# A change to a kernel

A Trainium2 kernel in raw Bass. Each change is traced through the code before it is run; then its result is given, and at the end why.

## The inputs

From the reference program:

~~~python
kernel_name = 'mk_seq_postln_d1_jaxref_r4_80aa3b'
~~~

The reference program's inputs, by name, type and shape:

~~~text
L0_attn_x: float32 [8, 512, 256]
L0_attn_ln1_w: float32 [256]
L0_attn_ln1_b: float32 [256]
L0_attn_Wqk: float32 [64, 256]
L0_attn_bqk: float32 [64]
L0_attn_Wv: float32 [512, 256]
L0_attn_bv: float32 [512]
L0_attn_Wg: float32 [512, 256]
L0_attn_bg: float32 [512]
L0_attn_Wo: float32 [256, 512]
L0_attn_bo: float32 [256]
L0_attn_ln2_w: float32 [256]
L0_attn_ln2_b: float32 [256]
L0_attn_gamma: float32 [4, 64]
L0_attn_beta: float32 [4, 64]
L0_attn_pos_emb: float32 [65]
L0_ffn_Wfc_s: float32 [256, 1024]
L0_ffn_bfc_s: float32 [1024]
L0_ffn_Wproj_s: float32 [1024, 256]
L0_ffn_bproj_s: float32 [256]
L0_ffn_Wr: float32 [256, 8]
L0_ffn_Wfc: float32 [8, 256, 1024]
L0_ffn_bfc: float32 [8, 1024]
L0_ffn_Wproj: float32 [8, 1024, 256]
L0_ffn_bproj: float32 [8, 256]
~~~

## The kernel

This version passes the check below. Parts that the changes do not touch are left out, as marked.

~~~python
from contextlib import ExitStack
import numpy as np
import concourse.bass as bass
from concourse import mybir
F32 = mybir.dt.float32
F32R = mybir.dt.float32r
BF16 = mybir.dt.bfloat16
I32 = mybir.dt.int32
U32 = mybir.dt.uint32
ALU = mybir.AluOpType
ACT = mybir.ActivationFunctionType
AX = mybir.AxisListType.X
P = 128
B, T, D = 8, 512, 256
N = B * T
QK = 64
E = 512
G = 64
MAX_REL = 32
HID = 1024
NE = 8
KD = D // P
KE = E // P
KH = HID // P
TT = T // P
NT = N // P
S = 512
ST = S // P
# ... lines 29 to 35 stand in the diff
ROUTED = BIG + SMALL
assert ROUTED % 2 == 0
SLOTS = UNITS * HS
# ... lines 39 to 44 left out
def is_int(n):
    return isinstance(n, int)
# ... lines 47 to 52 left out
def need(engine, sem, n):
    if not is_int(n) or n > 0:
        engine.wait_ge(sem, n)
class Links:
    def __init__(self, engine, sem):
        self.engine, self.sem, self.base, self.k, self.loop = engine, sem, 0, 0, None
# ... lines 59 to 64 left out
    def at(self, base):
        self.base, self.k = base, 0
# ... lines 67 to 91 left out
def build(nc, a, out):
    ctx = ExitStack()
    def sem(name):
        return ctx.enter_context(nc.semaphore(name))
    XHL = nc.dram_tensor("x1_parts", (B, P, 2 * KD * T), F32, kind="Internal").ap()
    X1D = nc.dram_tensor("x1_rows", (N, D), F32, kind="Internal").ap()
    XS = nc.dram_tensor("slot_rows", (SLOTS, ROW), F32, kind="Internal").ap()
    YY = nc.dram_tensor("expert_results", (2 * N, D), F32, kind="Internal").ap()
    with ctx:
        keep = lambda n, s, t: ctx.enter_context(nc.sbuf_tensor("k_" + n, s, t))
        ident = keep("ident", [P, P], F32)
        ones2 = keep("ones2", [2, P], F32R)
# ... lines 104 to 106 left out
        SHW = 1 - FIRST % 2
        wfc1 = [keep(f"wfc1{p}", [P, KD, HID], F32R) for p in "hl"]
        wpj1 = [keep(f"wpj1{p}", [P, KH, D], F32R) for p in "hl"]
        bfc = [keep(f"bfc{i}", [P, KH], F32) for i in range(2)]
# ... lines 111 to 117 stand in the diff
        experts(nc, a, out, locals())
# ... lines 119 to 125 stand in the diff
        sb = lambda n, s, t=F32: ctx.enter_context(nc.sbuf_tensor("s_" + n, s, t))
        sem = lambda n: ctx.enter_context(nc.semaphore(n))
        pair = lambda n, s: [sb(n + p, s, F32R) for p in "hl"]
# ... lines 129 to 131 left out
        bias = sb("bias", [P, G])
        ln2 = sb("ln2", [P, 2, D])
        wr = sb("wr", [P, KD, NE])
        wqk, wv, wg, wo = (pair(n, s) for n, s in (("wqk", [P, 2, KD, P]), ("wv", [P, KD, E]),
# ... lines 136 to 144 left out
        xT = sb("xT", [P, KD, T])
        v = sb("v", [P, TT, E])
        qk = sb("qk", [P, 2, T])
        qkr = sb("qkr", [P, 2, T])
        heads = sb("heads", [P, 2, T])
        kT = sb("kT", [P, TT, P])
        att = sb("att", [P, TT, P])
# ... lines 152 to 158 stand in the diff
        x1T = sb("x1T", [P, KD, T])
        x1h, x1l = pair("x1", [P, KD, T])
# ... lines 161 to 163 left out
        half = sb("half", [P, 2 * TT], I32)
        raw = wstage[:, :, :].rearrange("p a n -> p (a n)")
# ... lines 166 to 171 stand in the diff
        ld_w = [sem(f"{n}_loaded") for n in ("wv", "wqk", "wg", "wo")]
        ld_x, ld_r = sem("x_loaded"), sem("residual_loaded")
        ld_s = sem("shared_weights_loaded")
        filled = sem("slots_emptied")
        wh_rd, wl_rd, split_s = sem("weights_hi_ready"), sem("weights_lo_ready"), sem("shared_weights_split")
# ... lines 177 to 179 left out
        o_mm, o_ev, g_mm, g_ev = (sem(n) for n in ("o_product", "o_evacuated", "gate_product", "gate_ready"))
# ... lines 181 to 186 left out
        x1h_rd, x1l_rd, sh_st, x1_st = (sem(n) for n in ("x1h_ready", "x1l_ready", "parts_stored", "x1_stored"))
        tab_rd, z_scaled = sem("tables_ready"), sem("z_scaled")
        block = ctx.enter_context(nc.Block())
        x_view = a["x"].rearrange("(b t p) d -> b p t d", b=B, p=P)
        x1_view = X1D.rearrange("(b t p) d -> b p t d", b=B, p=P)
        EMPTYINGS = B - 2
        EMPTY_ROWS = SLOTS // P // EMPTYINGS
# ... lines 194 to 209 left out
        def _(sp):
            sp.dma_start(x_in[:, :, :], bidx(x_view, 0)).then_inc(ld_x, 16)
            def load(done, *pairs):
                for dst, src in pairs:
                    sp.dma_start(dst, src).then_inc(done, 16)
# ... lines 215 to 223 left out
            load(ld_c, (ln2[:, :, :], a["ln2"]), (wr[:, :, :], a["wr"]), (empty[:, :], a["empty"]),
                 (bfc[SHW][:, :], a["bfc"][NE]), (bpj_raw[SHW][:, :], a["bproj"][NE]))
# ... lines 226 to 233 stand in the diff
                c = b - 2
                if last:
                    sp.wait_ge(x1_rd, c + 1)
                    sp.dma_start(bidx(x1_view, c), x1[:, :, :]).then_inc(x1_st, 16)
# ... lines 238 to 244 left out
                if last:
                    dst = XHL[bass.ds(c, 1)].rearrange("b p n -> (b p) n")
                    sp.wait_ge(x1h_rd, 2 * c + 2)
                    sp.dma_start(dst[:, 0:KD * T], x1h[:, :, :].bitcast(F32).rearrange("p k n -> p (k n)")).then_inc(sh_st, 16)
                    sp.wait_ge(x1l_rd, 2 * c + 2)
                    sp.dma_start(dst[:, KD * T:], x1l[:, :, :].bitcast(F32).rearrange("p k n -> p (k n)")).then_inc(sh_st, 16)
                if is_int(b) and b == 0:
                    sp.wait_ge(ld_c, 16 * CONSTS)
                if not is_int(b) or b < EMPTYINGS:
                    dst = XS.rearrange("(q p r) w -> q p r w", p=P, r=EMPTY_ROWS)[bass.ds(b, 1)].rearrange("q p r w -> (q p) r w")
                    sp.dma_start(dst, empty[:, :].rearrange("p (o w) -> p o w", o=1).to_broadcast([P, EMPTY_ROWS, ROW])).then_inc(filled, 16)
                if is_int(b) and b == 0:
# ... lines 257 to 267 stand in the diff
        @block.gpsimd
        def _(pool):
            nc.gpsimd.memset(lgT[:, :], 0.0)
            nc.gpsimd.memset(att[:, :, :], 0.0).then_inc(tab_rd, 1)
            pool.wait_ge(ld_s, 16)
            for c in range(2):
                w = (wfc1, wpj1)[c]
                src = wstage[:, c, :].rearrange("p (k n) -> p k n", k=w[0].shape[1])
                nc.gpsimd.tensor_scalar(w[0][:, :, :], src, 1.0, 0.0, ALU.mult, ALU.add).then_inc(split_s, 1)
                pool.wait_ge(split_s, 2 * c + 1)
                nc.gpsimd.tensor_tensor(w[1][:, :, :], src, w[0][:, :, :].bitcast(F32), ALU.subtract).then_inc(split_s, 1)
# ... lines 279 to 293 left out
            pool.wait_ge(split_s, 4)
        @block.scalar
        def _(act):
            copy = lambda o, i: nc.scalar.activation(o, i, ACT.Copy)
            def weights_hi(n):
                act.wait_ge(ld_w[n], 16)
                copy(weights[n][0][:], raws[n]).then_inc(wh_rd, 1)
            def x_transposed(b):
                for c in range(KD):
                    act.wait_ge(xT_mm, 2 * b + c + 1)
                    nc.scalar.activation(xT[:, c, :], bank[(7, 0)[c]][:, :], ACT.Identity, scale=vec[:, L1W + c:L1W + c + 1],
                                         bias=vec[:, L1B + c:L1B + c + 1]).then_inc(xT_ev, 1)
# ... lines 306 to 313 stand in the diff
                    act.wait_ge(kT_mm, b + 1)
                    copy(kT[:, :, :].rearrange("p t (o n) -> p t o n", o=2),
                         bank[4][:, :].rearrange("p (t o n) -> p t o n", t=TT, o=2)[:, :, 1:2, :].to_broadcast([P, TT, 2, QK])).then_inc(kT_ev, 1)
                if main:
# ... lines 318 to 323 stand in the diff
                if main:
                    for s in range(2):
                        act.wait_ge(q_mm, 2 * b + s + 1)
                        need(act, qkr_rd, 2 * (b - 1) + s + 1)
                        nc.scalar.activation(qk[:, s, :], bank[4 + s][:, :], ACT.Silu,
                                             bias=vec[:, BQK + s:BQK + s + 1]).then_inc(q_ev, 1)
                    if is_int(b) and b == 0:
                        for m in range(KE):
                            act.wait_ge(g_mm, 4 * b + m + 1)
                            nc.scalar.activation(u[:, m, :], bank[m][:, :], ACT.Silu,
                                                 bias=vec[:, BG + m:BG + m + 1]).then_inc(g_ev, 1)
                        keys()
                    else:
                        keys()
                        for m in range(KE):
                            act.wait_ge(g_mm, 4 * b + m + 1)
                            nc.scalar.activation(u[:, m, :], bank[m][:, :], ACT.Silu,
                                                 bias=vec[:, BG + m:BG + m + 1]).then_inc(g_ev, 1)
                    act.wait_ge(kv_mm, b + 1)
                    nc.scalar.activation(kvh[:, :], bank[6][:, :], ACT.Copy, scale=1.0 / T).then_inc(kv_ev, 1)
# ... lines 344 to 349 stand in the diff
                        need(act, x1l_rd, 2 * (c - 1) + k + 1)
                        copy(x1T[:, k, :], bank[4 + k][:, :]).then_inc(x1T_ev, 1)
                    need(act, sh_st, 32 * c)
                    for k in range(KD):
                        act.wait_ge(x1T_ev, 2 * c + k + 1)
                        copy(x1h[:, k, :], x1T[:, k, :]).then_inc(x1h_rd, 1)
                if main:
# ... lines 357 to 365 stand in the diff
            for n in (1, 2, 3):
                weights_hi(n)
            steps(act, step, end=B + 3)
        @block.vector
        def _(dve):
            link = Links(dve, dve_own)
            tt = nc.vector.tensor_tensor
# ... lines 373 to 389 left out
            def xT_rest(b):
                for c in range(KD):
                    dve.wait_ge(xTh_rd, 2 * b + c + 1)
                    tt(xTl[:, c, :], xT[:, c, :], xTh[:, c, :].bitcast(F32), ALU.subtract).then_inc(xTl_rd, 1)
            def two_rows(dst, src, n, before=0):
                need(dve, tab_rd, before)
                link(nc.vector.tensor_copy(row_h[:, 0:n], src))
# ... lines 397 to 404 stand in the diff
                        dve.wait_ge(o_ev, 4 * B)
                        link(tt(z[:, :, :], z[:, :, :], ln2[:, 0:1, :].to_broadcast([P, TT, D]), ALU.mult))
                        dve.wait_ge(res_rd, B)
                        tt(z[:, :, :], z[:, :, :], x_res[:, :, :], ALU.add).then_inc(res_used, 1)
                    dve.wait_ge(res_used, c + 1)
                    stats([z[:, t, :] for t in range(TT)], TT)
# ... lines 411 to 423 stand in the diff
                        last_i = tt(qkr[:, s, :], qk[:, s, :], rope[:, s, :], ALU.mult)
                        last_i.then_inc(qkr_rd, 1)
# ... lines 426 to 431 left out
                if o:
                    yo = [bank[6 + t // 2][:, t % 2 * D:t % 2 * D + D] for t in range(TT)]
                    stats(yo, TT, lambda t: t % 2 or dve.wait_ge(o_mm, 2 * (b - 1) + t // 2 + 1))
# ... lines 435 to 459 left out
                def x1_rest():
                    for k in range(KD):
                        dve.wait_ge(x1h_rd, 2 * c + k + 1)
                        tt(x1l[:, k, :], x1T[:, k, :], x1h[:, k, :].bitcast(F32), ALU.subtract).then_inc(x1l_rd, 1)
                def rest(m):
                    dve.wait_ge(uh_rd, 4 * b + m + 1)
                    tt(ul[:, m, :], u[:, m, :], uh[:, m, :].bitcast(F32), ALU.subtract).then_inc(ul_rd, 1)
                if main:
                    for m in range(KE):
                        dve.wait_ge(u_mm, 4 * b + m + 1)
                        tt(u[:, m, :], u[:, m, :], bank[1 + m][:, :], ALU.mult).then_inc(u_ml, 1)
                        if m:
                            rest(m - 1)
                        elif last:
# ... lines 474 to 480 stand in the diff
            x_normed(0)
            def weights_lo(n):
                dve.wait_ge(wh_rd, n + 1)
                tt(weights[n][1][:], raws[n], weights[n][0][:].bitcast(F32), ALU.subtract).then_inc(wl_rd, 1)
# ... lines 485 to 513 left out
        def _(pe):
            mm, tr = nc.tensor.matmul, nc.tensor.transpose
            def three(o, wh, wl, xh, xl, start, stop):
                mm(o, wh, xl, start=start, stop=False)
                mm(o, wl, xh, start=False, stop=False)
                return mm(o, wh, xh, start=False, stop=stop)
            def transposes(src, banks, done):
                for c in range(KD):
# ... lines 522 to 531 stand in the diff
                    pe.wait_ge(xTh_rd, 2 * b + 2)
                    pe.wait_ge(xTl_rd, 2 * b + 2)
                    for t in range(TT):
                        if t:
                            need(pe, u_ml, 4 * (b - 1) + t)
                        cols = slice(t * P, (t + 1) * P)
                        mm(bank[t][:, :], ones2[:, :], bv2[:, :], start=True, stop=False)
                        for k in range(KD):
                            last_i = three(bank[t][:, :], xTh[:, k, cols], xTl[:, k, cols], wv[0][:, k, :], wv[1][:, k, :],
                                           False, k == KD - 1)
                        last_i.then_inc(v_mm, 1)
                if not is_int(b) or b >= 3:
                    pe.wait_ge(lt_ev, b - 2)
                    for t in range(TT):
                        last_i = tr(bank[7][:, t * P:(t + 1) * P], lgT[:, t * P:(t + 1) * P], ident[:, :])
# ... lines 547 to 584 left out
                def gate():
                    if at(0):
                        pe.wait_ge(wl_rd, 3)
                    for m in range(KE):
                        pe.wait_ge(v_ev, 4 * b + m + 1)
                        rows = slice(m * P, (m + 1) * P)
                        for k in range(KD):
                            last_i = three(bank[m][:, :], wg[0][:, k, rows], wg[1][:, k, rows], xTh[:, k, :], xTl[:, k, :],
                                           k == 0, k == KD - 1)
                        last_i.then_inc(g_mm, 1)
                if main:
# ... lines 596 to 599 left out
                    for t in range(TT):
                        last_i = mm(bank[6][:, :], kT[:, t, :], v[:, t, :], start=t == 0, stop=t == TT - 1)
                    last_i.then_inc(kv_mm, 1)
                if ahead:
                    pe.wait_ge(xn_ready, b + 2)
                    need(pe, o_ev, 4 * b)
                    pe.wait_ge(g_ev, 4 * b + 1)
# ... lines 607 to 612 stand in the diff
                        pe.wait_ge(x1T_ev, 2 * c)
                    transposes(x1, (4, 5), x1T_mm)
                if main:
                    pe.wait_ge(kvl_rd, b + 1)
                    pe.wait_ge(lq_rd, 16 * b + 16)
                    for m in range(KE):
# ... lines 619 to 622 left out
                        rows = slice(m * P, (m + 1) * P)
                        out = bank[1 + m]
                        mm(out[:, :], kvh[:, rows], lq[:, :], start=True, stop=False)
                        mm(out[:, :], kvl[QK:P, rows], lq[QK:P, :], start=False, stop=False)
                        for t in range(TT):
# ... lines 628 to 633 stand in the diff
                    pe.wait_ge(x1l_rd, 2 * c + 2)
                    if ahead:
                        pe.wait_ge(xT_ev, 2 * (b + 1) + 1)
                    if at(B):
                        pe.wait_ge(o_ev, 4 * B)
                    if at(B + 1):
                        pe.wait_ge(lg_ev, c)
# ... lines 641 to 646 stand in the diff
            pe.wait_ge(tab_rd, 2)
            steps(pe, step, end=B + 3)
STEP_LINKS = 33
SMALL_LINKS = 3
BLOCK_LINKS = 11
# ... lines 652 to 658 stand in the diff
        sem = lambda n: ctx.enter_context(nc.semaphore(n))
        SHW = shared["SHW"]
        wfc = [[sb(f"wfc0{p}", [P, KD, HID], F32R) for p in "hl"]]
        wpj = [[sb(f"wpj0{p}", [P, KH, D], F32R) for p in "hl"]]
        wfc.insert(SHW, wfc1)
# ... lines 664 to 670 stand in the diff
        hh = [sb(f"hh{i}", [P, S], F32R) for i in range(RING)]
        hl = [sb(f"hl{i}", [P, S], F32R) for i in range(RING)]
        y = sb("y", [P, ST, D])
        dest = [sb(f"dest{i}", [P, ST], I32) for i in range(2)]
# ... lines 675 to 689 left out
        trib = sb("trib", [P, 2, P], BF16)
        st = sb("mst", [P, 2 * TT, 6])
# ... lines 692 to 706 stand in the diff
        meta_rd = sem("slots_meta_ready")
        acc_rd = sem("acc_ready")
# ... lines 709 to 715 left out
        x1_view = X1D.rearrange("(t p) d -> p t d", p=P)
# ... lines 717 to 737 left out
        AFTER = [(-1, 1), (-1, 3), (-1, 4), (-1, 6), (-1, 7), (0, 1), (0, 3), (0, 4), (0, 5), (0, 6)]
        SUMS = {(LATE[-1] + n, j): piece for (n, j), piece in zip(AFTER, PIECES)}
# ... lines 740 to 746 stand in the diff
            blocks_fn(FIRST + 1, side(1), WITH_T, 0, r=1, r_next=2)
            for first, rounds, small in ((2, (BIG - 3) // 2, False), (BIG + 1, (SMALL - 3) // 2, True)):
# ... lines 749 to 757 left out
        def _(sp):
            def parts(n, i):
# ... lines 760 to 769 stand in the diff
                parts(n, n % 2)
            sp.wait_ge(own_rd, 1)
            def expert(r, i, small=False):
                e = sp.value_load(owner[0:1, bass.ds(r, 1)], min_val=0, max_val=NE - 1)
                w = a["wall"][bass.ds(e, 1)].rearrange("e p a n -> (e p) a n")
                for c in range(2):
                    need(sp, w_rd[c], r * 4)
                    sp.dma_start(wstage[:, c, :], w[:, c, :]).then_inc(ld_w[c], 16)
                    if c == 0:
# ... lines 779 to 784 left out
                        src = xs_view[0][bass.ds(r, 1)] if nt == ST else xs_view[1][bass.ds(r - BIG, 1)]
# ... lines 786 to 808 left out
            for b in range(B):
                for k in (1, 0):
                    if b >= PAIRS:
                        sp.wait_ge(*((o_rd, (b - PAIRS + 1) * TT) if k == 0 else (yy_rd, b - PAIRS + 1)))
                    src = yy_view[k].rearrange("p (b t) d -> b p t d", t=TT)[b]
                    sp.dma_start(pairs[b % PAIRS][:, k * TT * D:(k + 1) * TT * D].rearrange("p (t d) -> p t d", t=TT),
                                 src).then_inc(ld_y[b % PAIRS], 16)
            sp.wait_ge(last_rd, TT)
            sp.dma_start(out_view[B - 1], acc[:, (B - 1) * TT:, :]).then_inc(o_out, 16)
            sp.wait_ge(o_out, 16 * B)
        @block.gpsimd
        def _(pool):
# ... lines 821 to 826 stand in the diff
                nc.gpsimd.tensor_scalar(rows[:, :, D], cst[:, TOK:TOK + NT], 1.0, float(k * N), ALU.mult, ALU.add)
                nc.gpsimd.tensor_scalar(rows[:, :, D + 1], cnt[:, 4 + k, :], 1.0, 0.0, ALU.mult, ALU.add).then_inc(rows_rd, 1)
                pool.wait_ge(rows_rd, k + 1)
                for t in range(NT):
                    pool.indirect_dma_start(XS, bass.IndirectOffsetOnAxis(pos[k][:, t:t + 1].bitcast(U32), 0),
                                            rows[:, t, :], None).then_inc(sent[k], 16)
# ... lines 833 to 837 left out
            def weights_hi(r, c):
                pool.wait_ge(ld_w[c], r * 16 + 16)
                pool.wait_ge((fc_mm, pj_mm)[c], (r + FIRST - 1) * KH)
# ... lines 841 to 909 left out
        def _(dve):
# ... lines 911 to 923 left out
            def choose(k):
                link(red(cnt[:, 2 + k, :], over_experts(rt[0][:, :, :]), AX, ALU.max))
                link(tt(rt[2][:, :, :], rt[0][:, :, :], per_expert(cnt[:, 2 + k, :]), ALU.is_equal))
                link(tt(rt[2][:, :, :], rt[2][:, :, :], per_token(cst[:, KEY:KEY + NE]), ALU.mult))
                link(red(cnt[:, 6, :], over_experts(rt[2][:, :, :]), AX, ALU.max))
                link(tt(choice[k][:, :, :], rt[2][:, :, :], per_expert(cnt[:, 6, :]), ALU.is_equal))
                if k == 0:
                    link(stt(rt[0][:, :, :], choice[0][:, :, :], -2.0, rt[0][:, :, :], ALU.mult, ALU.add))
            def gates():
                tt(both[:, :], choice[0][:, :, :].rearrange("p e t -> p (e t)"), choice[1][:, :, :].rearrange("p e t -> p (e t)"),
                   ALU.add).then_inc(both_rd, 1)
                link(tt(cnt[:, 7, :], cnt[:, 2, :], cnt[:, 3, :], ALU.add))
                link(nc.vector.reciprocal(cnt[:, 7, :], cnt[:, 7, :]))
                for k in range(2):
                    last = tt(cnt[:, 4 + k, :], cnt[:, 2 + k, :], cnt[:, 7, :], ALU.mult)
# ... lines 939 to 945 stand in the diff
                link(nc.vector.tensor_tensor_scan(rt[2][:, :, :].rearrange("p e t -> p (e t)"), cst[:, GO_ON:GO_ON + NE * NT],
                                                  rt[1][:, :, :].rearrange("p e t -> p (e t)"), 0.0, ALU.mult, ALU.add))
# ... lines 948 to 992 left out
            def split_piece(r, i, piece, small):
# ... lines 994 to 1004 left out
                tt(w[1], src, w[0].bitcast(F32), ALU.subtract).then_inc(w_rd[c], 1)
            def slots_meta(r, i, small):
# ... lines 1007 to 1013 left out
                link(nc.vector.tensor_copy(row_h[:, 0:D], bpj_raw[i][:, :]))
                link(tt(row_t[:, 0:D], bpj_raw[i][:, :], row_h[:, 0:D].bitcast(F32), ALU.subtract))
                link(ts(row_t[:, 0:D], row_t[:, 0:D], mask2[:, 1:2], None, ALU.mult))
                stt(bpj[i][:, :], row_h[:, 0:D].bitcast(F32), mask2[:, 0:1], row_t[:, 0:D], ALU.mult, ALU.add).then_inc(bpj_rd, 1)
# ... lines 1018 to 1025 stand in the diff
                    dve.wait_ge(ld_acc, 16)
                for t in range(ST):
                    tok = bass.ds((n - ROUTED if late(n) else n) * ST + t, 1)
                    x1 = acc[:, tok, :] if late(n) else rows[:, tok, 0:D]
                    tt(acc[:, tok, :].rearrange("p o d -> p (o d)"), yb[i][t // 2][:, t % 2 * D:t % 2 * D + D],
                       x1.rearrange("p o d -> p (o d)"), ALU.add).then_inc(acc_rd, 1)
            def total(piece, batch_rows):
                for b in batch_rows:
                    sums = pairs[b % PAIRS]
                    if piece == "sum":
                        dve.wait_ge(yy_rd, b + 1)
                        if b >= FIRST:
                            dve.wait_ge(acc_rd, b * TT + TT)
# ... lines 1039 to 1049 left out
                if piece == "rstd":
                    b, n = batch_rows[0], len(batch_rows) * TT
                    at, now = slice(b % 2 * TT, b % 2 * TT + n), slice(b * TT, b * TT + n)
# ... lines 1053 to 1055 left out
                    stt(mean[:, now], m_now[:, at], -1.0, r_now[:, at], ALU.mult, ALU.mult).then_inc(st_rd, 1)
            def tokens(n, i, plan, bank0, r=None, r_next=None, small=False):
                for k, (kind, j) in enumerate(plan):
                    cols = slice(0, P * (ST if r is None else size(r, small)))
                    if kind == "T":
                        cols = slice(0, size(r_next, small) * P)
                        dve.wait_ge(xh_rd, r_next * 2 + j + 1)
                        tt(xl[1 - i][:, j, cols], fcb[(bank0 + k) % 4][:, cols], xh[1 - i][:, j, cols].bitcast(F32), ALU.subtract).then_inc(xl_rd, 1)
                        continue
                    dve.wait_ge(hh_rd, n * KH + j + 1)
                    tt(hl[j % RING][:, cols], h[j % 2][:, cols], hh[j % RING][:, cols].bitcast(F32), ALU.subtract).then_inc(hl_rd, 1)
                    if is_int(n) and (n, j) in beside:
# ... lines 1068 to 1073 stand in the diff
                        total(*SUMS[n, j])
                    if r_next is not None:
                        split_piece(r_next, 1 - i, j, small)
                if r_next is not None:
                    slots_meta(r_next, 1 - i, small)
            def counted(n, *args, **kw):
# ... lines 1080 to 1083 left out
                else:
                    kw.setdefault("small", False)
                    first = 2 if kw.get("r") is None else FIRST + (BIG + 1 if kw["small"] else 2)
# ... lines 1087 to 1107 left out
        def _(pe):
            mm = nc.tensor.matmul
            def project(n, i, j, r, small):
                w = buffer(n, i, r)
                pe.wait_ge(hl_rd, n * KH + j + 1)
                if j == 0:
# ... lines 1114 to 1117 left out
                    if late(n) and n < LATE[0] + 2:
                        pe.wait_ge(y_ev, tiles(n - FIRST - 1, False))
                    elif late(n):
                        pe.wait_ge(acc_rd, (n - 1 - ROUTED) * ST)
                    elif r is None or (is_int(r) and r < 2):
# ... lines 1123 to 1129 stand in the diff
                    cols = slice(t * P, (t + 1) * P)
                    if j == 0:
                        mm(o, ones2[:, :], bpj[w][:, :], start=t % 2 == 0, stop=False, skip_group_check=True)
                    hs = (hh[j % RING], hl[j % RING], hh[j % RING])
                    for p, ws in enumerate((1, 0, 0)):
                        last = mm(o, hs[p][:, cols], wpj[w][ws][:, j, :], start=False,
                                  stop=j == KH - 1 and p == 2, skip_group_check=True)
# ... lines 1137 to 1143 stand in the diff
                        okind, oj = plan[k - 4]
                        if okind == "fc":
# ... lines 1146 to 1152 stand in the diff
                        else:
                            pe.wait_ge(xl_rd, r * 2 + oj + 1)
                    b = fcb[(bank0 + k) % 4]
# ... lines 1156 to 1162 left out
                    if j == 0:
                        if r is None:
                            pe.wait_ge(ld_xT[i], ((n - ROUTED if late(n) else n) - i) * 16 + 32)
# ... lines 1166 to 1171 left out
                    cols = slice(0, P * (ST if r is None else size(r, small)))
                    for c in range(KD):
                        for p, (ws, xs) in enumerate(((0, xl), (1, xh), (0, xh))):
# ... lines 1175 to 1189 stand in the diff
                            project(n - 1, 1 - i, KH - 2 + j, None, small)
                        else:
                            project(n - 1, 1 - i, KH - 2 + j, None if is_int(r) and r == 0 else r - 1, small)
# ... lines 1193 to 1220 left out
def layout(i):
    f = {k: np.asarray(v) for k, v in i.items()}
    A, F = "L0_attn_", "L0_ffn_"
    halves = lambda x: np.concatenate([x[..., QK // 2:], x[..., :QK // 2]], -1)
    twice = lambda x, y: np.stack([np.concatenate([x, y]), np.concatenate([halves(x), halves(y)])], 1)
    chunks = lambda x: x.reshape(-1, P, x.shape[-1]).transpose(1, 0, 2)
# ... lines 1227 to 1231 left out
    rows = np.zeros((2, 2, E), np.float32)
# ... lines 1233 to 1239 left out
    bfc = np.concatenate([f[F + "bfc"], f[F + "bfc_s"][None]]).reshape(NE + 1, KH, P).transpose(0, 2, 1)
# ... lines 1241 to 1255 left out
~~~

## The check

Each version is built for the chip and then run in the instruction-level simulator with its race detector on. The run must end, and the outputs must be finite and agree with the reference within bounds. A version can fail by a data race, a semaphore race, a deadlock, NaN or inf, wrong values, a read of memory that it has not written, or a refusal by the build. The simulator fills memory that was never written with NaN and refuses most reads of bytes that still belong to an earlier tile.

## Change 1, to the kernel above

~~~diff
--- before.py
+++ after.py
@@ -29,7 +29,7 @@
 HS = S // 2
 HT = HS // P
 SHARED = N // S
-FIRST = SHARED - 3
+FIRST = SHARED - 2
 UNITS = (2 * N - NE) // HS + NE
 BIG = (UNITS - NE) // 2
 SMALL = UNITS - 2 * BIG
@@ -111,7 +111,9 @@
         bpj_raw = [keep(f"bpj_raw{i}", [2, D], F32) for i in range(2)]
         bpj = [keep(f"bpj{i}", [2, D], F32R) for i in range(2)]
         xTh, xTl = [keep(f"xT{p}", [P, KD, T], F32R) for p in "hl"]
+        uh = keep("uh", [P, KE, T], F32R)
         ld_xT = [sem(f"parts_loaded{i}") for i in range(2)]
+        fc_mm, h_ev, hh_rd, hl_rd, pj_mm = (sem(n) for n in ("fc_product", "h_ready", "hh_ready", "hl_ready", "proj_product"))
         row_t = keep("row_t", [2, E], F32)
         row_h = keep("row_h", [2, E], F32R)
         attention(nc, a, locals())
@@ -119,7 +121,8 @@
 def attention(nc, a, shared):
     ident, ones2, mask2, logits = (shared[k] for k in ("ident", "ones2", "mask2", "logits"))
     wstage, wfc1, wpj1, bpj_raw, bpj = (shared[k] for k in ("wstage", "wfc1", "wpj1", "bpj_raw", "bpj"))
-    row_t, row_h, xTh, xTl, ld_xT = (shared[k] for k in ("row_t", "row_h", "xTh", "xTl", "ld_xT"))
+    row_t, row_h, xTh, xTl, uh, ld_xT = (shared[k] for k in ("row_t", "row_h", "xTh", "xTl", "uh", "ld_xT"))
+    fc_mm, h_ev, hh_rd, hl_rd, pj_mm = (shared[k] for k in ("fc_mm", "h_ev", "hh_rd", "hl_rd", "pj_mm"))
     bfc, SHW = shared["bfc"], shared["SHW"]
     XHL, X1D, XS = shared["XHL"], shared["X1D"], shared["XS"]
     with ExitStack() as ctx:
@@ -152,7 +155,7 @@
         kvh, kvl = pair("kv", [P, E])
         lq = sb("lq", [P, T], F32R)
         u = sb("u", [P, KE, T])
-        uh, ul = pair("u", [P, KE, T])
+        ul = sb("ul", [P, KE, T], F32R)
         z = sb("z", [P, TT, D])
         lgT = sb("lgT", [P, T])
         x1 = sb("x1", [P, TT, D])
@@ -166,6 +169,8 @@
         raw_v, raw_g = raw[:, 0:1024].rearrange("p (k n) -> p k n", k=KD), raw[:, 1024:2048].rearrange("p (k n) -> p k n", k=KD)
         raw_qk = raw[:, 2048:2560].rearrange("p (s k n) -> p s k n", s=2, k=KD)
         raw_o = raw[:, 2560:3584].rearrange("p (k n) -> p k n", k=KE)
+        e_h = [xT[:, k, :] for k in range(KD)]
+        e_hh, e_hl = ([w[i][:, k, :] for i in range(2) for k in range(KD)] for w in (wg, wv))
         raw_bv, raw_bo = raw[0:2, 3584:3584 + E], shared["bpj_raw"][1 - SHW]
         bank = [ctx.enter_context(nc.psum_tensor(f"bank{i}", [P, 512], F32)) for i in range(8)]
         ld_v0, ld_c0, ld_c1, ld_c = sem("norm_consts_loaded"), sem("bias_rows_loaded"), sem("rope_loaded"), sem("consts_loaded")
@@ -226,8 +231,16 @@
             skew = a["ext"][G - 1:G - 1 + (2 * G - 2) * G].rearrange("(j n) -> j n", n=2 * G - 2)[:, 0:G]
             for h in range(2):
                 sp.dma_start(bias[h * G:(h + 1) * G, :], skew).then_inc(ld_c, 16)
+            def first_parts(n):
+                done, dst = (((g_mm, 4 * B), (xTh[:, :, :], xTl[:, :, :])), ((o_mm, 2 * B), (uh[:, 0:KD, :], uh[:, KD:, :])))[n]
+                sp.wait_ge(*done)
+                sp.wait_ge(sh_st, 32 * (B - 2))
+                for q in range(2):
+                    sp.dma_start(dst[q].bitcast(F32), XHL[n].rearrange("p (q k n) -> q p k n", q=2, k=KD)[q]).then_inc(ld_xT[n], 16)
             def step(b):
                 main, ahead, o, last = stages(b)
+                if is_int(b) and b >= B:
+                    first_parts(b - B)
                 if o:
                     need(sp, res_used, b - 1)
                     sp.dma_start(x_res[:, :, :], bidx(x_view, b - 1)).then_inc(ld_r, 16)
@@ -257,11 +270,6 @@
                     sp.wait_ge(wl_rd, 4)
                     sp.dma_start(wstage[:, :, :], a["wall"][NE]).then_inc(ld_s, 16)
             steps(sp, step, B - 2)
-            sp.wait_ge(g_mm, 4 * B)
-            sp.wait_ge(sh_st, 32)
-            src = XHL[0].rearrange("p (q n) -> p q n", q=2)
-            for q, dst in enumerate((xTh, xTl)):
-                sp.dma_start(dst[:, :, :].bitcast(F32).rearrange("p k n -> p (k n)"), src[:, q, :]).then_inc(ld_xT[0], 16)
             sp.wait_ge(x1_st, 16 * B)
             sp.wait_ge(sh_st, 32 * B)
             sp.wait_ge(filled, 16 * EMPTYINGS)
@@ -306,8 +314,19 @@
                 for c in range(KD):
                     act.wait_ge(xT_ev, 2 * b + c + 1)
                     copy(xTh[:, c, :], xT[:, c, :]).then_inc(xTh_rd, 1)
+            def expert_chunk(j):
+                act.wait_ge(fc_mm, j + 1)
+                need(act, hl_rd, j - 1)
+                nc.scalar.activation(e_h[j % 2], bank[j % 2][:, :], ACT.Gelu_apprx_tanh, bias=bfc[SHW][:, j:j + 1]).then_inc(h_ev, 1)
+                act.wait_ge(h_ev, j + 1)
+                need(act, pj_mm, j - 3)
+                copy(e_hh[j % 4], e_h[j % 2]).then_inc(hh_rd, 1)
+            def beside(*chunks):
+                for j in chunks:
+                    expert_chunk(j)
             def step(b):
                 main, ahead, o, last = stages(b)
+                at = lambda n: is_int(b) and b == n
                 def keys():
                     act.wait_ge(heads_rd, 2 * b + 2)
                     copy(lq[QK:P, :], heads[QK:P, 0, :]).then_inc(lqh_rd, 1)
@@ -318,6 +337,8 @@
                     for t in range(TT):
                         act.wait_ge(v_mm, 4 * b + t + 1)
                         nc.scalar.activation(v[:, t, :], bank[t][:, :], ACT.Silu).then_inc(v_ev, 1)
+                if at(B + 2):
+                    beside(7)
                 if not is_int(b) or b >= 3:
                     act.wait_ge(lg_mm, b - 2)
                     copy(logits[:, bass.ds((b - 3) * TT, TT), :], bank[7][:, :].rearrange("p (t n) -> p t n", t=TT)[:, :, 0:NE]).then_inc(lg_ev, 1)
@@ -344,6 +365,8 @@
                 if ahead:
                     x_transposed(b + 1)
                 c = b - 2
+                if at(B):
+                    beside(0, 1)
                 if last:
                     for k in range(KD):
                         act.wait_ge(x1T_mm, 2 * c + k + 1)
@@ -357,9 +380,15 @@
                     for m in range(KE):
                         act.wait_ge(u_ml, 4 * b + m + 1)
                         copy(uh[:, m, :], u[:, m, :]).then_inc(uh_rd, 1)
+                if at(B):
+                    beside(2)
+                if at(B + 1):
+                    beside(6)
                 if last:
                     act.wait_ge(lt_mm, c + 1)
                     copy(lgT[0:NE, :], bank[7][0:NE, :]).then_inc(lt_ev, 1)
+                if at(B):
+                    beside(3, 4, 5)
             weights_hi(0)
             act.wait_ge(ld_v0, 32)
             x_transposed(0)
@@ -397,8 +426,13 @@
                 link(tt(row_t[:, 0:n], src, row_h[:, 0:n].bitcast(F32), ALU.subtract))
                 link(nc.vector.tensor_scalar(row_t[:, 0:n], row_t[:, 0:n], mask2[:, 1:2], None, ALU.mult))
                 stt(dst, row_h[:, 0:n].bitcast(F32), mask2[:, 0:1], row_t[:, 0:n], ALU.mult, ALU.add).then_inc(tab_rd, 1)
+            def beside(*chunks):
+                for j in chunks:
+                    dve.wait_ge(hh_rd, j + 1)
+                    tt(e_hl[j % 4], e_h[j % 2], e_hh[j % 4].bitcast(F32), ALU.subtract).then_inc(hl_rd, 1)
             def step(b):
                 main, ahead, o, last = stages(b)
+                at = lambda n: is_int(b) and b == n
                 c = b - 2
                 if last:
                     if is_int(c) and c == B - 1:
@@ -411,13 +445,19 @@
                 if ahead:
                     dve.wait_ge(ld_x, 16 * (b + 2))
                     stats([x_in[:, t, :] for t in range(TT)], 0)
+                if at(B + 1):
+                    beside(3)
                 if ahead or last:
                     rstd(0 if ahead else TT, 2 * TT if last else TT)
+                if at(B + 1):
+                    beside(4)
                 if last:
                     need(dve, x1_st, 16 * c)
                     for t in range(TT):
                         last_i = norm(x1[:, t, :], z[:, t, :], TT + t)
                     last_i.then_inc(x1_rd, 1)
+                if at(B + 1):
+                    beside(5)
                 if main:
                     for s in range(2):
                         dve.wait_ge(q_ev, 2 * b + s + 1)
@@ -474,7 +514,10 @@
                             x1_rest()
                     rest(KE - 1)
                 elif last:
+                    if at(B):
+                        beside(0, 1)
                     x1_rest()
+                    beside(*((2,) if at(B) else (6, 7)))
             dve.wait_ge(ld_x, 16)
             stats([x_in[:, t, :] for t in range(TT)], 0)
             rstd(0, TT)
@@ -522,10 +565,39 @@
                     for t in range(TT):
                         last = tr(bank[banks[c]][:, t * P:(t + 1) * P], src[:, t, c * P:(c + 1) * P], ident[:, :])
                     last.then_inc(done, 1)
+            def fc(j):
+                if j == 0:
+                    pe.wait_ge(ld_xT[0], 32)
+                    pe.wait_ge(split_s, 4)
+                    pe.wait_ge(tab_rd, 5)
+                need(pe, h_ev, j - 1)
+                rows = slice(j * P, (j + 1) * P)
+                for k in range(KD):
+                    last_i = three(bank[j % 2][:, :], wfc1[0][:, k, rows], wfc1[1][:, k, rows], xTh[:, k, :], xTl[:, k, :],
+                                   k == 0, k == KD - 1)
+                last_i.then_inc(fc_mm, 1)
+            def proj(j):
+                pe.wait_ge(hl_rd, j + 1)
+                for t in range(TT):
+                    out = bank[2 + t // 2][:, t % 2 * D:t % 2 * D + D]
+                    cols = slice(t * P, (t + 1) * P)
+                    if j == 0:
+                        mm(out, ones2[:, :], bpj[SHW][:, :], start=t % 2 == 0, stop=False, skip_group_check=True)
+                    for p, (hs, w) in enumerate(((e_hh, 1), (e_hl, 0), (e_hh, 0))):
+                        last_i = mm(out, hs[j % 4][:, cols], wpj1[w][:, j, :], start=False, stop=j == KH - 1 and p == 2,
+                                    skip_group_check=True)
+                last_i.then_inc(pj_mm, 1)
+            def beside(*chunks):
+                for j in chunks:
+                    fc(j)
+                    if j >= 2:
+                        proj(j - 2)
             def step(b):
                 main, ahead, o, last = stages(b)
                 c = b - 2
                 at = lambda n: is_int(b) and b == n
+                if at(B + 2):
+                    fc(KH - 1)
                 if main:
                     if at(0):
                         pe.wait_ge(wl_rd, 1)
@@ -607,6 +679,8 @@
                     transposes(xn, (7, 0), xT_mm)
                 if main:
                     pe.wait_ge(att_rd, b + 1)
+                if at(B):
+                    beside(0, 1)
                 if last:
                     pe.wait_ge(x1_rd, c + 1)
                     if not main:
@@ -628,6 +702,10 @@
                             cols = slice(t * P, (t + 1) * P)
                             last_i = mm(out[:, cols], v[:, t, rows], att[:, t, :], start=False, stop=t == TT - 1)
                         last_i.then_inc(u_mm, 1)
+                if at(B):
+                    beside(2)
+                if at(B + 1):
+                    beside(6)
                 if last:
                     if at(2):
                         pe.wait_ge(tab_rd, 5)
@@ -641,6 +719,11 @@
                     for k in range(KD):
                         last_i = three(bank[7][0:NE, :], wrh[:, k, :], wrl[:, k, :], x1h[:, k, :], x1l[:, k, :], k == 0, k == KD - 1)
                     last_i.then_inc(lt_mm, 1)
+                if at(B):
+                    beside(3, 4, 5)
+                if at(B + 2):
+                    for j in (5, 6, 7):
+                        proj(j)
             pe.wait_ge(ld_v0, 32)
             pe.wait_ge(xn_ready, 1)
             transposes(xn, (7, 0), xT_mm)
@@ -652,7 +735,8 @@
 def experts(nc, a, out, shared):
     ident, ones2, mask2, logits = (shared[k] for k in ("ident", "ones2", "mask2", "logits"))
     wstage, wfc1, wpj1, bfc, bpj_raw, bpj = (shared[k] for k in ("wstage", "wfc1", "wpj1", "bfc", "bpj_raw", "bpj"))
-    row_t, row_h, xTh, xTl, ld_xT = (shared[k] for k in ("row_t", "row_h", "xTh", "xTl", "ld_xT"))
+    row_t, row_h, xTh, xTl, uh, ld_xT = (shared[k] for k in ("row_t", "row_h", "xTh", "xTl", "uh", "ld_xT"))
+    fc_mm, h_ev, hh_rd, hl_rd, pj_mm = (shared[k] for k in ("fc_mm", "h_ev", "hh_rd", "hl_rd", "pj_mm"))
     XHL, X1D, XS, YY = (shared[k] for k in ("XHL", "X1D", "XS", "YY"))
     with ExitStack() as ctx:
         sb = lambda n, s, t=F32: ctx.enter_context(nc.sbuf_tensor("s_" + n, s, t))
@@ -664,7 +748,7 @@
         wpj.insert(SHW, wpj1)
         rows = sb("rows", [P, NT, ROW])
         acc = sb("acc", [P, NT, D])
-        xh, xl = [xTh, sb("blk_xh", [P, KD, S], F32R)], [xTl, sb("blk_xl", [P, KD, S], F32R)]
+        xh, xl = [xTh, uh[:, 0:KD, :]], [xTl, uh[:, KD:, :]]
         xb = sb("xb", [P, ST, ROW])
         RING = 4
         h = [sb(f"h{i}", [P, S]) for i in range(2)]
@@ -692,15 +776,17 @@
         m_now, r_now, var, tmp = (sb(n, [P, 2 * TT]) for n in ("m_now", "r_now", "mvar", "mtmp"))
         half = sb("mhalf", [P, 2 * TT], I32)
         mean, rs = sb("mmean", [P, NT]), sb("mrs", [P, NT])
-        fcb = [ctx.enter_context(nc.psum_tensor(f"fc_bank{i}", [P, 512], F32)) for i in range(4)]
-        yb = [[ctx.enter_context(nc.psum_tensor(f"y_bank{i}{k}", [P, 512], F32)) for k in range(2)] for i in range(2)]
-        ld_c, ld_rows = sem("route_consts_loaded"), sem("rows_loaded")
+        psum = lambda n: ctx.enter_context(nc.psum_tensor(n, [P, 512], F32))
+        fcb, yb = [], []
+        for i in range(2):
+            fcb += [psum(f"fc_bank{2 * i + k}") for k in range(2)]
+            yb.append([psum(f"y_bank{i}{k}") for k in range(2)])
+        ld_c, ld_rows, ld_rows0 = sem("route_consts_loaded"), sem("rows_loaded"), sem("first_rows_loaded")
         ld_acc = sem("acc_loaded")
         ld_w = [sem(f"expert_{n}_loaded") for n in ("fc", "pj")]
         ld_b, ld_xb, ld_y = [sem(f"expert_biases_loaded{i}") for i in range(2)], sem("slots_loaded"), [sem(f"results_loaded{i}") for i in range(PAIRS)]
         whi_rd = [sem(f"expert_{n}_hi_ready") for n in ("fc", "pj")]
         w_rd, bpj_rd = [sem(f"expert_{n}_split") for n in ("fc", "pj")], sem("expert_bias_split")
-        fc_mm, h_ev, hh_rd, hl_rd, pj_mm = (sem(n) for n in ("fc_product", "h_ready", "hh_ready", "hl_ready", "proj_product"))
         t_mm, xh_rd, xl_rd = sem("slots_transposed"), sem("slots_hi_ready"), sem("slots_lo_ready")
         y_ev, y_out = sem("y_evacuated"), sem("results_scattered")
         cum_rd, tri_rd, st_rd = sem("counts_read"), sem("masks_ready"), sem("statistics_ready")
@@ -740,7 +826,7 @@
         NORMS = {(LATE[-1] + n, j): b for b, (n, j) in enumerate([(-1, 6), (-1, 7), (0, 1), (0, 3), (0, 5), (0, 6)])}
         POOL_ADDS = (2, 3, 4, 5)
         def order(blocks_fn, engine):
-            for n in range(FIRST - 1):
+            for n in range(1, FIRST - 1):
                 blocks_fn(n, n % 2, PLAIN, 0)
             blocks_fn(FIRST - 1, (FIRST - 1) % 2, FIRST_T, 0, r_next=0)
             blocks_fn(FIRST, side(0), WITH_T, 2, r=0, r_next=1)
@@ -760,10 +846,10 @@
                 src = XHL[bass.ds(n, 1)].rearrange("b p (q n) -> (b p) q n", q=2)
                 for q, dst in enumerate((xh, xl)):
                     sp.dma_start(dst[i][:, :, :].bitcast(F32).rearrange("p k n -> p (k n)"), src[:, q, :]).then_inc(ld_xT[i], 16)
+            sp.dma_start(rows[:, 0:ST, 0:D], x1_view[:, 0:ST, :]).then_inc(ld_rows0, 16)
             sp.dma_start(cst[:, :], a["route"]).then_inc(ld_c, 16)
             sp.dma_start(tri[:, :, :], a["tri"]).then_inc(ld_c, 16)
-            parts(1, 1)
-            sp.dma_start(rows[:, :, 0:D], x1_view).then_inc(ld_rows, 16)
+            sp.dma_start(rows[:, ST:, 0:D], x1_view[:, ST:, :]).then_inc(ld_rows, 16)
             sp.dma_start(acc[:, FIRST * ST:, :], x1_view[:, FIRST * ST:, :]).then_inc(ld_acc, 16)
             for n in range(2, FIRST):
                 sp.wait_ge(fc_mm, (n - 1) * KH)
@@ -821,6 +907,7 @@
             for k in range(2):
                 if k == 0:
                     pool.wait_ge(own_rd, 1)
+                    pool.wait_ge(ld_rows0, 16)
                     pool.wait_ge(ld_rows, 16)
                 else:
                     pool.wait_ge(sent[0], 16 * NT)
@@ -939,7 +1026,7 @@
                 link(last)
             def counts():
                 dve.wait_ge(cum_mm, 1)
-                c = yb[1][0]
+                c = yb[0][0]
                 nc.vector.tensor_copy(rt[3][:, :, :].rearrange("p e t -> p (e t)"), c[:, 0:NE * NT])
                 link(nc.vector.tensor_copy(rt[1][:, :, :].rearrange("p e t -> p (e t)"), c[:, NE * NT:]))
                 nc.vector.tensor_copy(cnt[:, 6, 0:1], rt[1][:, 0, 0:1]).then_inc(cum_rd, 1)
@@ -1018,8 +1105,8 @@
             def masks():
                 dve.wait_ge(ld_c, 32)
                 nc.vector.tensor_copy(trib[:, :, :], tri[:, :, :]).then_inc(tri_rd, 1)
-            beside = {(0, 0): lambda: choose(1), (0, 1): gates, (0, 3): counts, (0, 4): starts, (0, 5): slots_in_blocks,
-                      (0, 6): slots, (1, 0): owners}
+            beside = {(1, 0): lambda: choose(1), (1, 1): gates, (1, 4): counts, (1, 5): starts, (1, 6): slots_in_blocks,
+                      (1, 7): slots, (2, 0): owners}
             def shared_result(n, i):
                 dve.wait_ge(pj_mm, (n + 1) * KH)
                 if late(n):
@@ -1068,6 +1155,8 @@
                         beside[n, j]()
                     if j == 2 and (r is None or (is_int(r) and r == 0)) and not (is_int(n) and n in (0, LATE[0])):
                         if is_int(n) and n == 1:
+                            dve.wait_ge(ld_rows0, 16)
+                        if is_int(n) and n == 2:
                             dve.wait_ge(ld_rows, 16)
                         shared_result(n - 1, 1 - i)
                     if is_int(n) and (n, j) in SUMS:
@@ -1123,7 +1212,7 @@
                         need(pe, acc_rd, (n - 1) * ST)
                     else:
                         pe.wait_ge(y_ev, tiles(r - 1, small))
-                    if is_int(n) and n == 1:
+                    if is_int(n) and n == 2:
                         pe.wait_ge(cum_rd, 1)
                 for t in range(ST if r is None else size(r, small)):
                     o = yb[i][t // 2][:, t % 2 * D:t % 2 * D + D]
@@ -1137,7 +1226,6 @@
                 last.then_inc(pj_mm, 1)
             def tokens(n, i, plan, bank0, r=None, r_next=None, small=False):
                 w = buffer(n, i, r)
-                first = is_int(n) and n == 0
                 before = PLAIN if r is None else FIRST_T if is_int(r) and r == 0 else WITH_T
                 for k, (kind, j) in enumerate(plan):
                     if k >= 4:
@@ -1146,7 +1234,7 @@
                             pe.wait_ge(h_ev, n * KH + oj + 1)
                         else:
                             pe.wait_ge(xl_rd, r_next * 2 + oj + 1)
-                    elif not first:
+                    else:
                         okind, oj = before[k - 4]
                         if okind == "fc":
                             pe.wait_ge(h_ev, (n - 1) * KH + oj + 1)
@@ -1175,15 +1263,16 @@
                             last = mm(b[:, cols], wfc[w][ws][:, c, rows_], xs[i][:, c, cols], start=c == 0 and p == 0,
                                       stop=c == KD - 1 and p == 2)
                     last.then_inc(fc_mm, 1)
-                    if first and j == 3:
+                    if is_int(n) and n == 1 and j == 4:
                         pe.wait_ge(both_rd, 1)
                         pe.wait_ge(tri_rd, 1)
-                        c = yb[1][0]
+                        c = yb[0][0]
+                        pe.wait_ge(acc_rd, ST)
                         mm(c[:, 0:NE * NT], trib[:, 0, :], both[:, :], start=True, stop=True)
                         mm(c[:, NE * NT:], trib[:, 1, :], both[:, :], start=True, stop=True).then_inc(cum_mm, 1)
                     if j >= 2:
                         project(n, i, j - 2, r, small)
-                    elif not first:
+                    elif not (is_int(n) and n == 1):
                         if is_int(n) and n == LATE[0]:
                             project(n - 1, 1 - i, KH - 2 + j, ROUTED - 1, small)
                         elif r is None:
~~~

### Trace

**1. Hunks in order.**
- `FIRST`: 5 becomes 6 (SHARED = 8); SHW = 1 - FIRST % 2 goes 0 to 1.
- `uh` and five semaphores (`fc_mm`, `h_ev`, `hh_rd`, `hl_rd`, `pj_mm`) move to the outer scope.
- `e_h` aliases `xT`; `e_hh` aliases `wg`; `e_hl` aliases `wv`.
- SP: `first_parts(0/1)` fills `xTh/xTl` and `uh` in steps 8 and 9; the old tail load goes.
- ACT, DVE, PE: shared block 0 (chunks 0 to 7) runs in steps 8 to 10, in banks 0,1 (fc) and 2,3 (projection).
- Experts: `blk_xh/blk_xl` become halves of `uh`; PSUM order is fc0, fc1, y0, fc2, fc3, y1; `rows` loads in two parts; blocks start at n=1; routing moves to blocks 1 and 2, with its counts in `yb[0][0]`.

**2. Space and names.** `uh` is 4·512·4 = 8 KiB per partition, and two 4 KiB tiles leave experts. Attention only moves its `uh`. The net is zero. All moved names are unpacked in both functions, and `ul` keeps its own allocation.

**3. First loads.** Could `xTh` be overwritten while read? `first_parts(0)` waits `g_mm` 32, after batch 7's gates. Those are the same buffers and wait as the removed tail load. XHL[0] needs its store: `sh_st` 192 is six batches of 32, and SP has issued c=0..5 before step 8, so only their full completion gives 192. At step 9 SP has already passed 192, so c=6 increments cannot stand in. `uh` is replaced after `o_mm` 16, when every output projection has read it. XHL[n] matches `(q k n)` with q selecting the high or low part. SP's step range is in left-out code. The c=7 store requires step 9; a step 10 would index a third tuple, but c=8 would not exist.

**4. Aliases.** Is `xT` still read when chunk 0 writes `e_h[0]`? ACT waits `fc_mm` 1; fc(0) waits `ld_xT[0]` 32, which follows `g_mm` 32. Gate 7 used `xTl`, made by DVE from `xT`, so the reads are over. `wg` and `wv` have had their last matmuls by the same wait. For rings: chunk 4 writes `e_hh[0]` after `pj_mm` 1; chunk 2 writes `e_h[0]` after `hl_rd` 1; DVE writes `e_hl[0]` for chunk 4 after `hh_rd` 5, which already carries `pj_mm` 1. Chunk 7 uses `hl_rd` 6 and `pj_mm` 4. Each covers exactly the previous user.

**5. Banks.** fc(j) waits `h_ev` j-1, so fc(2) waits 1 before bank 0 is reused. At first use, batch 7's banks 1 to 4 were read by DVE for `u_ml`. The output projection consumes `uh/ul` made from that `u`; the `o_ev` wait under `ahead` indicates that it precedes line 607 in its step, though its lines are left out. Projection 0 also waits `hl_rd` 1, issued by DVE after its step-7 reads. x1 transposes use 4,5 and router work uses 7, apart from 0 to 3. The start flag `t % 2 == 0` clears each of banks 2,3 once; the second half overwrites clear bits, as the Trainium skill's PSUM page describes for disjoint columns.

**6. Operand readiness.** fc(0) waits `split_s` 4, so both split weights exist. `tab_rd` 5 covers the setup rows; which five increments is partly left out, but `bpj[SHW]` has its split rows made by `two_rows`. `bfc[SHW]` is in the same `ld_c` group as the raw bias. SHW=1 places these in index 1 consistently, and `wfc.insert(1, wfc1)` agrees.

**7. Do steps 8 to 10 deadlock?**
- PE step 8: fc0, fc1, x1 transpose, fc2, proj0, router, fc3, proj1, fc4, proj2, fc5, proj3.
- ACT: chunks 0,1; x1T/x1h; 2; router copy; 3,4,5.
- DVE: 0,1; x1_rest; 2; then in step 9: 3, rstd, 4, norm, 5, x1_rest, 6, 7.

ACT chunk 4 needs `hl_rd` 3, given by DVE in step 8. Chunk 5 needs `hl_rd` 4, from DVE chunk 3 in step 9, whose preceding waits (`o_ev` 32, residual) depend on nothing after chunk 3. PE proj3 needs the same 4. PE's x1 transpose of c=7 follows proj3; `x1_rd` 8 comes before DVE's chunk 5, while fc5 needs only `h_ev` 4. Step 9: fc6 needs `h_ev` 5, proj4 `hl_rd` 5. DVE then waits `hh_rd` 8; PE reaches fc(7) in step 10 after the c=7 router, whose `x1l_rd` 16 precedes DVE's chunks 6,7. The last three projections wait up to `hl_rd` 8. It ends.

**8. Handoff.** The five counters hold 8 at entry. Block 1's first waits are `h_ev` 8+j+1, and its first four banks use `(n-1)*KH` values up to 4, already met. Attention wrote banks 2,3; the new PSUM order puts `yb[0]` third and fourth, hence the same addresses if the freed banks are reissued in order. The allocator itself is not printed. `ld_xT[1]` at n=1 is 32. SP loads n=2 after `fc_mm` 8, and PE waits 64. Late block 6 has index 30 (ROUTED = 24): 6·16+32 = 128, equal to four side-0 loads; block 7 also needs 128.

**9. Routing bank.** Does the count product overwrite block 0's result? PE at n=1, j=4 waits `acc_rd` 4; DVE made those additions at j=2, before reaching counts at (1,4). The `both_rd` producer is at (1,1). fc(4) precedes the PE waits, so DVE can receive its chunk. Project(2,0) waits `cum_rd` 1, and counts reads the bank before that increment. No cycle or overwrite.

**10. Split rows.** Result 0 reads tiles 0 to 3 after `ld_rows0`; result 1, at n=2, waits `ld_rows`. Pool waits both before sending. The new loads have disjoint destinations.

**11. Fewer late blocks.** Two remain, 30 and 31. `AFTER` now starts in the first late block at j=1. Could DVE wait for results that need its own later chunk? Printed DVE `tokens` contains no routed evacuation, so that work is on another engine; PE projects the last two routed chunks at j=0,1 of block 30. ACT can continue through chunk 3 with DVE stopped after chunk 1. Whether evacuation and scatter fit inside that reach is in left-out lines, as is `PIECES`. A cycle is not shown.

**12. Weighing.** No printed access lacks an order. The riskiest new access, the count matmul into `yb[0][0]`, closes with `pe.wait_ge(acc_rd, ST)`. The remaining doubt is the tightened late sums, a possible deadlock rather than a traced one. The forecast is a pass.

Verdict before the run: it passes the check (chance of passing: 73 in 100).

### Result

The version read memory that it had not written, or went out of bounds.

~~~text
RuntimeError: Attempt to read data for psum tensor y_bank00 (id: 11) accessed memory that's potentially conflicting with
  - bank2 (line 175, 
~~~

## Trying a fix

The message, cut after "line 175,", says that a read of `y_bank00` touched memory still marked as `bank2`. In attention, `proj(0)` to `proj(7)` put block 0's result into `bank[2 + t // 2]`, allocated in attention's own stack. Experts allocates new PSUM tensors; `order` now starts at n=1, so nothing writes `yb[0]` before DVE at n=1, j=2 calls `shared_result(0, 0)` and reads it. Step 8 took equal addresses as enough, but those bytes belong to the earlier tensor. The changed allocation order and the skipped n=0 set this off. A repair has to keep one allocation alive from write to read, for both halves: `y_bank01` over `bank3` has the same slip. Holding two banks in `build` saves a copy and extra space. Other operands carried over, `uh`, `xTh`, `xTl`, `bpj` among them, already live there.

~~~diff
--- before.py
+++ after.py
@@ -117,4 +117,5 @@
         row_t = keep("row_t", [2, E], F32)
         row_h = keep("row_h", [2, E], F32R)
+        y_bank0 = [ctx.enter_context(nc.psum_tensor(f"y_bank0{k}", [P, 512], F32)) for k in range(2)]
         attention(nc, a, locals())
         experts(nc, a, out, locals())
@@ -173,5 +174,6 @@
         e_hh, e_hl = ([w[i][:, k, :] for i in range(2) for k in range(KD)] for w in (wg, wv))
         raw_bv, raw_bo = raw[0:2, 3584:3584 + E], shared["bpj_raw"][1 - SHW]
-        bank = [ctx.enter_context(nc.psum_tensor(f"bank{i}", [P, 512], F32)) for i in range(8)]
+        bank = [shared["y_bank0"][i - 2] if i in (2, 3) else ctx.enter_context(nc.psum_tensor(f"bank{i}", [P, 512], F32))
+                for i in range(8)]
         ld_v0, ld_c0, ld_c1, ld_c = sem("norm_consts_loaded"), sem("bias_rows_loaded"), sem("rope_loaded"), sem("consts_loaded")
         ld_w = [sem(f"{n}_loaded") for n in ("wv", "wqk", "wg", "wo")]
@@ -781,5 +783,5 @@
         for i in range(2):
             fcb += [psum(f"fc_bank{2 * i + k}") for k in range(2)]
-            yb.append([psum(f"y_bank{i}{k}") for k in range(2)])
+            yb.append([psum(f"y_bank{i}{k}") for k in range(2)] if i else shared["y_bank0"])
         ld_c, ld_rows, ld_rows0 = sem("route_consts_loaded"), sem("rows_loaded"), sem("first_rows_loaded")
         ld_acc = sem("acc_loaded")
~~~

Block 0's projections and `shared_result(0, 0)` now name the same two tensors, so no ownership changes between write and read. Each phase still holds eight banks: two shared and six of its own. The physical order shifts, but the printed accesses name banks one by one. The remaining risk is a fault that this read hid, above all the late sums of step 11 or a left-out count that still expects n=0; that risk is moderate. Chance of passing: 82 in 100.

The patched version passed the check.

The run confirms the hand-over through shared tensors and step 11's late sums under this check; the patched version was not run on a chip. The patch removes the fault of ownership that the checker reports, but it leaves the computation as it was: the same instructions and waits hand over the same sums, without a copy, and only the tensors' scope and the placement of the banks differ. It quiets the check and gives up no part of the change. One correction: "The changed allocation order and the skipped n=0 set this off" blames two things. The skipped n=0 alone suffices; the order only decides which earlier bank lies beneath. `y_bank01` is mended too, though no run tested it alone.

## Why change 1 failed

The deciding rule is the check's: most reads of bytes that still belong to an earlier tile are refused, DVE's read here among them, and a satisfied `pj_mm` count does not transfer them. Before the change, `order` began at n=0, so PE wrote `yb[0]` under its experts name before `shared_result` read it.

On a chip, the message already places `y_bank00` on `bank2`'s bytes, and no printed line overwrites the sum before the read. Only the checker objects here; not run.

The trace in hindsight. Step 8 went wrong. It saw that "Attention wrote banks 2,3" and that `yb[0]` would lie on "the same addresses if the freed banks are reissued in order", then treated equal addresses as enough. It did not ask under which name the bytes were written.

The printed code allowed that question: each function opened its PSUM tensors in its own `ExitStack`. Step 2 had followed `uh` and the moved names across the two functions, but not the banks. The patched version holds the two handed-over banks in `build`, as the change already did for `uh`.

Step 8's "values up to 4" is also doubtful: `before[k - 4]` for the first four k takes the last four plan entries, likely giving `h_ev` waits of 5 to 8. Those are met as well, so nothing turns on it. Step 12's "No printed access lacks an order" answers a different question from ownership. Its named doubt, a deadlock in the late sums, did not occur in the passing run.

To carry over. When a change makes one phase hand a result to the next through SBUF or PSUM, check that writer and reader use the same tensor in a scope that spans both; a matching address and a satisfied semaphore do not pass a checker that tracks which tile owns the bytes.
